# Macaron block: layer-norm normalise and y scaling moved from VectorE to GpSimd, new front/tail step schedule, earlier y-bank evacuation

A Trainium2 kernel in raw Bass, reviewed for correctness before it was run.

## The reference

~~~python
import numpy as np
import jax
import jax.numpy as jnp
def _softmax(x, axis=-1):
    return jax.nn.softmax(x, axis=axis)
def _gelu(x):
    return jax.nn.gelu(x, approximate=True)
def _silu(x):
    return jax.nn.silu(x)
def _sigmoid(x):
    return jax.nn.sigmoid(x)
def _layernorm(x, axis=-1, eps=1e-05):
    m = jnp.mean(x, axis=axis, keepdims=True)
    v = jnp.var(x, axis=axis, keepdims=True)
    return (x - m) / jnp.sqrt(v + eps)
def _scatter_add(tgt, idx, src, axis=0):
    return tgt.at[idx].add(src)
def _segment_sum(src, seg, n):
    return jax.ops.segment_sum(src, seg, n)
kernel_name = 'mk_macaron_d1_jaxref_r8_867f2d'
def setup_inputs(seed: int=0):
    np.random.seed(seed)
    _w = jnp.asarray
    def _L0_attn_setup():
        import jax, jax.numpy as jnp
        import numpy as np
        B, L, D = (2, 256, 128)
        H, HD = (16, 64)
        LD = 32
        key = jax.random.key(seed)
        ks = jax.random.split(key, 6)
        s = lambda fan_in: 1.0 / np.sqrt(fan_in)
        x_bld = jax.random.normal(ks[0], (B, L, D), dtype=jnp.float32)
        Wq = jax.random.normal(ks[1], (D, H, HD), dtype=jnp.float32) * s(D)
        Wkv_down = jax.random.normal(ks[2], (D, LD), dtype=jnp.float32) * s(D)
        Wk_up = jax.random.normal(ks[3], (LD, H, HD), dtype=jnp.float32) * s(LD)
        Wv_up = jax.random.normal(ks[4], (LD, H, HD), dtype=jnp.float32) * s(LD)
        Wout = jax.random.normal(ks[5], (H, HD, D), dtype=jnp.float32) * s(H * HD)
        return {'x_bld': x_bld, 'Wq': Wq, 'Wkv_down': Wkv_down, 'Wk_up': Wk_up, 'Wv_up': Wv_up, 'Wout': Wout}
    _L0_attn_in = _L0_attn_setup()
    def _L0_ffn_setup():
        import jax, jax.numpy as jnp
        import numpy as np
        INT4_QMAX = 7.0
        def simulate_quantize_int4(w):
            scale = jnp.max(jnp.abs(w)) / INT4_QMAX
            q = jnp.clip(jnp.round(w / scale), -8.0, 7.0)
            return q * scale
        key = jax.random.key(seed)
        k_x, k_w, k_bias, k_a, k_b = jax.random.split(key, 5)
        d_in, features, rank = (128, 128, 16)
        x = jax.random.normal(k_x, (4, 1024, d_in), dtype=jnp.float32)
        kernel = jax.random.normal(k_w, (d_in, features), dtype=jnp.float32)
        bias = jax.random.normal(k_bias, (features,), dtype=jnp.float32)
        a = jax.random.normal(k_a, (d_in, rank), dtype=jnp.float32) * (1.0 / np.sqrt(d_in))
        b = jax.random.normal(k_b, (rank, features), dtype=jnp.float32) * 0.01
        return {'x': x, 'kernel': kernel, 'bias': bias, 'a': a, 'b': b}
    _L0_ffn_in = _L0_ffn_setup()
    _d = {'L0_attn_x_bld': _L0_attn_in['x_bld'], 'L0_attn_Wq': _L0_attn_in['Wq'], 'L0_attn_Wkv_down': _L0_attn_in['Wkv_down'], 'L0_attn_Wk_up': _L0_attn_in['Wk_up'], 'L0_attn_Wv_up': _L0_attn_in['Wv_up'], 'L0_attn_Wout': _L0_attn_in['Wout'], 'L0_ffn_kernel': _L0_ffn_in['kernel'], 'L0_ffn_bias': _L0_ffn_in['bias'], 'L0_ffn_a': _L0_ffn_in['a'], 'L0_ffn_b': _L0_ffn_in['b']}
    _x0 = _d['L0_attn_x_bld']
    _d['L0_attn_x_bld'] = jax.random.normal(jax.random.fold_in(jax.random.key(seed), 1), (16, 512, 128), dtype=_x0.dtype)
    del _x0
    return _d
def reference(L0_attn_x_bld, L0_attn_Wq, L0_attn_Wkv_down, L0_attn_Wk_up, L0_attn_Wv_up, L0_attn_Wout, L0_ffn_kernel, L0_ffn_bias, L0_ffn_a, L0_ffn_b):
    def _L0_attn_ref(x_bld, Wq, Wkv_down, Wk_up, Wv_up, Wout):
        import jax, jax.numpy as jnp
        import numpy as np
        B, L, D = (2, 256, 128)
        H, HD = (16, 64)
        LD = 32
        q_blhd = jnp.einsum('bld,dhk->blhk', x_bld, Wq)
        latent_bll = jnp.einsum('bld,dc->blc', x_bld, Wkv_down)
        k_blhd = jnp.einsum('blc,chk->blhk', latent_bll, Wk_up)
        v_blhd = jnp.einsum('blc,chk->blhk', latent_bll, Wv_up)
        attn = jnp.einsum('bqhd,bkhd->bhqk', q_blhd, k_blhd) / jnp.sqrt(jnp.asarray(HD, dtype=x_bld.dtype))
        l = x_bld.shape[1]
        mask = (jnp.arange(l)[None, :] <= jnp.arange(l)[:, None])[None, None]
        neg_inf = jnp.finfo(attn.dtype).min
        attn = jax.nn.softmax(jnp.where(mask, attn, neg_inf), axis=-1)
        y_blhd = jnp.einsum('bhqk,bkhd->bqhd', attn, v_blhd)
        return jnp.einsum('bqhd,hdo->bqo', y_blhd, Wout)
    def _L0_ffn_ref(x, kernel, bias, a, b):
        import jax, jax.numpy as jnp
        import numpy as np
        INT4_QMAX = 7.0
        def simulate_quantize_int4(w):
            scale = jnp.max(jnp.abs(w)) / INT4_QMAX
            q = jnp.clip(jnp.round(w / scale), -8.0, 7.0)
            return q * scale
        w = simulate_quantize_int4(kernel)
        y = jnp.einsum('bsd,df->bsf', x, w) + bias
        lora = jnp.einsum('bsr,rf->bsf', jnp.einsum('bsd,dr->bsr', x, a), b)
        return y + lora
    x = L0_attn_x_bld
    x = x + 0.5 * _L0_ffn_ref(_layernorm(x, axis=-1), L0_ffn_kernel, L0_ffn_bias, L0_ffn_a, L0_ffn_b)
    x = x + _L0_attn_ref(_layernorm(x, axis=-1), L0_attn_Wq, L0_attn_Wkv_down, L0_attn_Wk_up, L0_attn_Wv_up, L0_attn_Wout)
    x = x + 0.5 * _L0_ffn_ref(_layernorm(x, axis=-1), L0_ffn_kernel, L0_ffn_bias, L0_ffn_a, L0_ffn_b)
    return x
_drawn_inputs = setup_inputs
def setup_inputs(seed=0):
    import zlib
    import numpy as np
    out = dict(_drawn_inputs(seed))
    spreads = {}
    factors = {'L0_ffn_a': 8.0, 'L0_ffn_b': 8.0}
    for name, (base, spread) in spreads.items():
        noise = np.random.default_rng([zlib.crc32(name.encode()), seed]).standard_normal(out[name].shape)
        drawn = base * np.exp(spread * noise) if base else spread * noise
        out[name] = jnp.asarray(drawn.astype(out[name].dtype))
    for name, factor in factors.items():
        out[name] = (out[name] * factor).astype(out[name].dtype)
    return out
~~~

## The kernel before

This version passed the check below.

~~~python
from contextlib import ExitStack
import concourse.bass as bass
from concourse import mybir
F32 = mybir.dt.float32
F32R = mybir.dt.float32r
ALU = mybir.AluOpType
ACT = mybir.ActivationFunctionType
AX = mybir.AxisListType
P = 128
B, L, D = 16, 512, 128
H, HD, LD = 16, 64, 32
RANK = 16
TT = L // P
HG = P // LD
G = H // HG
EPS = 1e-5
QMAX = 7.0
MASKED = -3.0e38
ROUND = 1.5 * 2.0 ** 23
KS = 3 * LD
KM = KS + 1
F_UNITS = 9
HALF = H // 2
RING = 3
MAX_TILES = HALF * TT
A_DELAY = 6
A_ORDER = ([(0, i) for i in range(MAX_TILES)] + [(1, i) for i in range(A_DELAY)] + [(0, None)]
           + [(1, i) for i in range(A_DELAY, MAX_TILES)] + [(1, None)])
A_UNITS = len(A_ORDER)
A_TURNS = A_UNITS // RING
MAX_T = [A_ORDER.index((half, None)) for half in range(2)]
T_UNITS = 3
STEPS = G * TT
SCORES = STEPS * HG
DMA = 16
Q_DMAS = 3 * HG
def wait_batch(eng, sem, t, off, per, k):
    if isinstance(t, int):
        if t * per + off * per + k > 0:
            eng.wait_ge(sem, t * per + off * per + k)
    else:
        eng.wait_ge(sem, t * per + (off * per + k))
def nth(par):
    return DMA // 2, DMA - DMA // 2 * par
def units_of(s):
    first, n = 2, STEPS - 2
    return [] if s < first else list(range((s - first) * (A_UNITS - 1) // n, (s - first + 1) * (A_UNITS - 1) // n))
FRONT_AT = [2, 3, 5, 7, 8, 10, 12, 13, 14]
TAIL_AT = [6, 9, 11]
LAG = 2
BUFS = 4
def macaron_block(nc, x, wq, wkv_down, wk_up, wv_up, wout, ffn_w, ffn_bias, ffn_a, ffn_b, out):
    ctx = ExitStack()
    with ctx:
        def sb(name, shape, dt=F32):
            return ctx.enter_context(nc.sbuf_tensor(name, shape, dt))
        def sem(name):
            return ctx.enter_context(nc.semaphore(name))
        x_tiles = x.rearrange("b (i p) d -> b p i d", p=P)
        out_tiles = out.rearrange("b (i p) d -> b p i d", p=P)
        wq_in = sb("wq_in", [P, H * HD])
        wk_in = sb("wk_in", [LD, H * HD])
        wv_in = sb("wv_in", [LD, H * HD])
        wout_in = sb("wout_in", [P, H // 2, D])
        wkv3 = sb("wkv3", [P, 3, LD])
        ffn_in = sb("ffn_in", [P, D])
        a_in = sb("a_in", [P, RANK])
        b_in = sb("b_in", [RANK, D])
        half_bias = sb("half_bias", [P, D])
        identity = sb("identity", [P, P])
        ones = sb("ones", [P, P])
        neg_half = sb("neg_half", [P, TT])
        group_ones = sb("group_ones", [P, G, LD])
        corner = sb("corner", [P, L])
        wq_t = sb("wq_t", [P, H // 2, D])
        wk_t = sb("wk_t", [P, H // 2, LD])
        wv_t = sb("wv_t", [P, H // 2, LD])
        a_t = sb("a_t", [RANK, P])
        w_query = sb("w_query", [P, H // 2, 2, LD])
        w_out = sb("w_out", [P, G, D])
        w_ffn = sb("w_ffn", [P, D])
        absmax = sb("absmax", [P, 4])
        quant = sb("quant", [P, 2, D])
        x_in = sb("x_in", [P, 2, TT, D])
        xb = sb("xb", [P, TT, D])
        x1 = sb("x1", [P, 2, TT, D])
        x1_back = sb("x1_back", [P, TT, D])
        x2 = sb("x2", [P, TT, D])
        x2b = sb("x2b", [P, TT, D])
        x3 = sb("x3", [P, TT, D])
        f_stats = sb("f_stats", [P, 2, TT, 6])
        f_mv = sb("f_mv", [P, 2, TT, 2])
        f_var = sb("f_var", [P, 2, TT])
        f_rstd = sb("f_rstd", [P, 2, TT])
        t_stats = sb("t_stats", [P, TT, 6])
        t_mv = sb("t_mv", [P, TT, 2])
        t_var = sb("t_var", [P, TT])
        t_rstd = sb("t_rstd", [P, TT])
        xn = sb("xn", [P, TT, D])
        xn_t = sb("xn_t", [P, L])
        xn3 = sb("xn3", [P, TT, D])
        xn3_t = sb("xn3_t", [P, L])
        q_high = sb("q_high", [P, G, L], F32R)
        q_low = sb("q_low", [P, G, L], F32R)
        lat_staged = sb("lat_staged", [P, TT, LD])
        keys_staged = sb("keys_staged", [KS, L], F32R)
        q_stack = [sb(f"q_stack{i}", [KM, H, L], F32R) for i in range(2)]
        keys = [sb(f"keys{i}", [KM, L], F32R) for i in range(2)]
        lat = [sb(f"lat{i}", [P, TT, LD]) for i in range(2)]
        maxima = sb("maxima", [P, H * TT])
        max_t = [sb(f"max_t{i}", [HALF * TT, P], F32R) for i in range(2)]
        probs = [sb(f"probs{i}", [P, HG, L]) for i in range(BUFS)]
        den = sb("den", [P, L])
        den_inv = sb("den_inv", [P, L])
        y_sb = sb("y_sb", [P, G, L])
        y_norm = sb("y_norm", [P, G, L])
        banks = [ctx.enter_context(nc.psum_tensor(f"bank{i}", [P, L], F32)) for i in range(8)]
        ring, (aux, score0, score1, y_bank, den_bank) = banks[:RING], banks[RING:]
        scores = [score0, score1]
        w_loaded = sem("w_loaded")
        const_made = sem("const_made")
        w_pe = sem("w_pe")
        w_dve = sem("w_dve")
        w_chain = sem("w_chain")
        x_loaded = [sem("x_loaded0"), sem("x_loaded1")]
        xb_made = sem("xb_made")
        f_dve = sem("f_dve")
        f_moments = sem("f_moments")
        f_pool = sem("f_pool")
        f_rstd_made = sem("f_rstd_made")
        f_normed = sem("f_normed")
        f_full = sem("f_full")
        f_free = sem("f_free")
        qh_made = sem("qh_made")
        kh_made = sem("kh_made")
        x1_saved = [sem("x1_saved0"), sem("x1_saved1")]
        x1_loaded = sem("x1_loaded")
        q_stacked = [sem("q_stacked0"), sem("q_stacked1")]
        keys_landed = sem("keys_landed")
        lat_landed = sem("lat_landed")
        a_full = sem("a_full")
        a_free = [sem(f"a_free{i}") for i in range(RING)]
        max_landed = [sem("max_landed0"), sem("max_landed1")]
        s_full = sem("s_full")
        exp_done = sem("exp_done")
        p_ready = sem("p_ready")
        pv_done = sem("pv_done")
        y_free = sem("y_free")
        den_free = sem("den_free")
        den_made = sem("den_made")
        y_normed = sem("y_normed")
        t_dve = sem("t_dve")
        t_moments = sem("t_moments")
        t_pool = sem("t_pool")
        t_rstd_made = sem("t_rstd_made")
        x2b_made = sem("x2b_made")
        t_normed = sem("t_normed")
        t_full = sem("t_full")
        t_free = sem("t_free")
        out_stored = sem("out_stored")
        waits_passed = sem("waits_passed")
        def wait_batch_alone(eng, sem, t, off, per, k):
            wait_batch(eng, sem, t, off, per, k)
            eng.sem_inc(waits_passed, 1)
        def stages(t):
            known = isinstance(t, int)
            return [not known or 0 <= t + off < B for off in (0, 1, 2, -1)]
        LOOP_FROM, LOOP_TO = 2, B - 4
        def rounds(eng, one_round):
            for t in range(-2, LOOP_FROM):
                one_round(t, t % 2)
            with eng.Fori(LOOP_FROM, LOOP_TO, 2) as t:
                one_round(t, 0)
                one_round(t + 1, 1)
            for t in range(LOOP_TO, B + 1):
                one_round(t, t % 2)
        block = ctx.enter_context(nc.Block())
        @block.sync
        def _(sp):
            for dst, src in (
                (wq_in[:], wq.rearrange("d h k -> d (h k)")),
                (wk_in[:], wk_up.rearrange("c h k -> c (h k)")),
                (wv_in[:], wv_up.rearrange("c h k -> c (h k)")),
                (wout_in[:], wout.rearrange("(g e) k o -> (e k) g o", e=2)),
                (ffn_in[:], ffn_w), (a_in[:], ffn_a), (b_in[:], ffn_b),
                (wkv3[:, 0, :], wkv_down), (wkv3[:, 1, :], wkv_down), (wkv3[:, 2, :], wkv_down),
                (half_bias[:], ffn_bias.rearrange("(o f) -> o f", o=1).broadcast_to([P, D])),
            ):
                sp.dma_start(dst, src).then_inc(w_loaded, DMA)
            sp.dma_start(x_in[:, 0], x_tiles[0]).then_inc(x_loaded[0], DMA)
            def one_round(t, par):
                attend, top, prep, end = stages(t)
                def place_max(half):
                    wait_batch_alone(sp, a_free[MAX_T[half] % RING], t, 1 - half, A_TURNS, MAX_T[half] // RING + 1)
                    dst = q_stack[(1 + half + par) % 2][KS:KM, half * HALF:(half + 1) * HALF, :]
                    sp.dma_start(dst.rearrange("o h (i q) -> o (h i) q", q=P).bitcast(F32),
                                 max_t[half][:].bitcast(F32)).then_inc(max_landed[half], DMA)
                if attend:
                    place_max(1)
                if top:
                    wait_batch_alone(sp, f_free, t, 1, F_UNITS, 9)
                    wait_batch_alone(sp, pv_done, t, -1, STEPS, STEPS)
                    sp.dma_start(lat[1 - par][:], lat_staged[:]).then_inc(lat_landed, DMA)
                if end:
                    wait_batch_alone(sp, x1_saved[1 - par], t, -1, *nth(1 - par))
                    wait_batch_alone(sp, t_free, t, -2, T_UNITS, 1)
                    sp.dma_start(x1_back[:], out_tiles[t - 1]).then_inc(x1_loaded, DMA)
                if not isinstance(t, int) or t + 3 < B:
                    wait_batch_alone(sp, f_normed, t, 1, 2, 1)
                    wait_batch_alone(sp, xb_made, t, 1, 1, 1)
                    sp.dma_start(x_in[:, 1 - par], x_tiles[t + 3]).then_inc(x_loaded[1 - par], DMA)
                if prep:
                    wait_batch_alone(sp, f_free, t, 2, F_UNITS, 2)
                    sp.dma_start(out_tiles[t + 2], x1[:, par]).then_inc(x1_saved[par], DMA)
                if end:
                    wait_batch_alone(sp, t_free, t, -1, T_UNITS, 3)
                    sp.dma_start(out_tiles[t - 1], x3[:]).then_inc(out_stored, DMA)
                def stack_queries(half):
                    wait_batch_alone(sp, f_free, t, 2, F_UNITS, 3 + 2 * (half + 1))
                    wait_batch_alone(sp, s_full, t, 0, SCORES, SCORES // 2 * (half + 1))
                    g0 = 2 * half
                    for e in range(HG):
                        for part, src in enumerate((q_high, q_high, q_low)):
                            dst = q_stack[par][part * LD:(part + 1) * LD, g0 * HG:(g0 + 2) * HG, :]
                            dst = dst.rearrange("c (g e) l -> c g e l", e=HG)[:, :, e, :]
                            sp.dma_start(dst.bitcast(F32), src[e * LD:(e + 1) * LD, g0:g0 + 2, :].bitcast(F32)).then_inc(q_stacked[half], DMA)
                if prep:
                    stack_queries(0)
                if top:
                    place_max(0)
                if prep:
                    wait_batch_alone(sp, f_free, t, 2, F_UNITS, 8)
                    wait_batch_alone(sp, s_full, t, 0, SCORES, SCORES)
                    sp.dma_start(keys[par][0:KS, :].bitcast(F32), keys_staged[:].bitcast(F32)).then_inc(keys_landed, DMA)
                    stack_queries(1)
            rounds(sp, one_round)
            sp.wait_ge(out_stored, DMA * B)
            for saved in x1_saved:
                sp.wait_ge(saved, DMA * B // 2)
        @block.gpsimd
        def _(pool):
            nc.gpsimd.memset(identity[:], 0.0).then_inc(const_made, 1)
            nc.gpsimd.memset(ones[:], 1.0).then_inc(const_made, 1)
            nc.gpsimd.memset(neg_half[:], -0.5).then_inc(const_made, 1)
            nc.gpsimd.memset(corner[:], 0.0).then_inc(const_made, 1)
            nc.gpsimd.memset(group_ones[:], 0.0).then_inc(const_made, 1)
            pool.wait_ge(const_made, 7)
            nc.gpsimd.affine_select(out=identity[:], in_=identity[:], compare_op=ALU.not_equal, fill=1.0, base=0,
                                    pattern=[[-1, P]], channel_multiplier=1).then_inc(const_made, 1)
            nc.gpsimd.affine_select(out=corner[:, L - P:], in_=corner[:, L - P:], compare_op=ALU.is_ge, fill=MASKED, base=0,
                                    pattern=[[-1, P]], channel_multiplier=1).then_inc(const_made, 1)
            for g in range(G):
                nc.gpsimd.memset(group_ones[:, g, g::G], 1.0).then_inc(const_made, 1)
                pool.wait_ge(const_made, 10 + g)
            pool.wait_ge(w_dve, 1)
            def one_round(t, par):
                attend, top, prep, end = stages(t)
                def rstd(moments, per, k, off, mv, var, out_, chain, done):
                    wait_batch_alone(pool, moments, t, off, per, k)
                    nc.gpsimd.tensor_scalar(var, mv, EPS, None, ALU.add).then_inc(chain, 1)
                    wait_batch(pool, chain, t, off, per, k)
                    nc.gpsimd.tensor_tensor(out_, var, neg_half[:], ALU.pow).then_inc(done, 1)
                for s in range(STEPS):
                    if prep and s == 0:
                        wait_batch(pool, x_loaded[par], t, 2, *nth(par))
                        wait_batch(pool, f_free, t, 1, F_UNITS, 2)
                        nc.gpsimd.tensor_tensor(xb[:], x_in[:, par], half_bias[:, None, :].broadcast_to([P, TT, D]),
                                                ALU.add).then_inc(xb_made, 1)
                        rstd(f_moments, 2, 1, 2, f_mv[:, 0, :, 1], f_var[:, 0], f_rstd[:, 0], f_pool, f_rstd_made)
                    if attend:
                        n = min(P, L)
                        wait_batch_alone(pool, exp_done, t, 0, SCORES, HG * (s + 1))
                        diag = probs[s % BUFS][:, :, 0:n]
                        nc.gpsimd.affine_select(out=diag, in_=diag, compare_op=ALU.is_ge, fill=0.0, base=0,
                                                pattern=[[0, HG], [1, n]], channel_multiplier=-1).then_inc(p_ready, 1)
                    if end and s == 7:
                        rstd(t_moments, 1, 1, -1, t_mv[:, :, 1], t_var[:], t_rstd[:], t_pool, t_rstd_made)
                    if prep and s == 4:
                        rstd(f_moments, 2, 2, 2, f_mv[:, 1, :, 1], f_var[:, 1], f_rstd[:, 1], f_pool, f_rstd_made)
                    if end and s == 8:
                        wait_batch(pool, t_free, t, -1, T_UNITS, 1)
                        nc.gpsimd.tensor_tensor(x2b[:], x2[:], half_bias[:, None, :].broadcast_to([P, TT, D]),
                                                ALU.add).then_inc(x2b_made, 1)
            rounds(pool, one_round)
        @block.scalar
        def _(act):
            def one_round(t, par):
                attend, top, prep, end = stages(t)
                def read_max(half):
                    v = MAX_T[half]
                    wait_batch(act, a_full, t, 1 - half, A_UNITS, v + 1)
                    wait_batch(act, max_landed[half], t, 1 - half, DMA, 0)
                    nc.scalar.activation(max_t[half][:], ring[v % RING][0:MAX_TILES, 0:P], ACT.Copy,
                                         scale=-1.0).then_inc(a_free[v % RING], 1)
                def exp(s, e):
                    n = L - P * (s % TT)
                    u = HG * s + e
                    wait_batch(act, s_full, t, 0, SCORES, u + 1)
                    if e == 0:
                        wait_batch(act, pv_done, t, 0, STEPS, s - BUFS + 1)
                    nc.scalar.activation(probs[s % BUFS][:, e, 0:n], scores[u % 2][:, 0:n], ACT.Exp).then_inc(exp_done, 1)
                def read_y(off, g):
                    wait_batch(act, pv_done, t, off, STEPS, TT * (g + 1))
                    if g == 0:
                        wait_batch(act, y_normed, t, off - 1, G, G)
                    nc.scalar.activation(y_sb[:, g, :], y_bank[:], ACT.Copy).then_inc(y_free, 1)
                for s in range(STEPS):
                    if attend:
                        exp(s, 0)
                    if s == LAG and end:
                        read_y(-1, G - 1)
                        nc.scalar.activation(den[:], den_bank[:], ACT.Copy).then_inc(den_free, 1)
                    if s > LAG and (s - LAG) % TT == 0 and attend:
                        read_y(0, (s - LAG) // TT - 1)
                    if s == 1 and attend:
                        read_max(1)
                    if top and s and MAX_T[0] in units_of(s - 1):
                        read_max(0)
                    if attend:
                        exp(s, 1)
                    if end and s - 1 == TAIL_AT[1]:
                        wait_batch(act, t_full, t, -1, T_UNITS, 2)
                        nc.scalar.activation(xn3_t[:], aux[:], ACT.Copy).then_inc(t_free, 1)
                    if prep and s - 1 in FRONT_AT:
                        u = FRONT_AT.index(s - 1)
                        wait_batch(act, f_full, t, 2, F_UNITS, u + 1)
                        if u in (0, 2):
                            nc.scalar.activation(xn_t[:], aux[:], ACT.Copy).then_inc(f_free, 1)
                        elif 3 <= u < 3 + G:
                            wait_batch(act, q_stacked[(u - 3) // 2], t, 2, Q_DMAS * DMA, 0)
                            nc.scalar.activation(q_high[:, u - 3, :], aux[:], ACT.Copy).then_inc(qh_made, 1)
                        elif u == 3 + G:
                            wait_batch(act, keys_landed, t, 2, DMA, 0)
                            nc.scalar.activation(keys_staged[:], aux[0:KS, :], ACT.Copy).then_inc(kh_made, 1)
                        elif u == 4 + G:
                            wait_batch(act, lat_landed, t, 2, DMA, 0)
                            nc.scalar.activation(lat_staged[:].rearrange("p i c -> p (i c)"), aux[:, 0:TT * LD],
                                                 ACT.Copy).then_inc(f_free, 1)
                    if attend:
                        exp(s, 2)
                        exp(s, 3)
            rounds(act, one_round)
        @block.tensor
        def _(pe):
            pe.wait_ge(w_loaded, 11 * DMA)
            pe.wait_ge(const_made, 9 + G)
            for j in range(H // 2):
                nc.tensor.transpose(ring[j // 4][:, (j % 4) * P:(j % 4 + 1) * P], wq_in[:, j * P:(j + 1) * P], identity[:])
                nc.tensor.transpose(ring[2][:, j * LD:(j + 1) * LD], wk_in[:, j * P:(j + 1) * P], identity[0:LD, 0:LD])
                nc.tensor.transpose(aux[:, j * LD:(j + 1) * LD], wv_in[:, j * P:(j + 1) * P], identity[0:LD, 0:LD])
            nc.tensor.transpose(score0[0:RANK, 0:P], a_in[:], identity[:]).then_inc(w_pe, 1)
            pe.wait_ge(w_dve, 2)
            nc.tensor.transpose(score1[0:1, 0:P], absmax[:, 0:1], identity[:]).then_inc(w_pe, 1)
            nc.tensor.matmul(score0[:, 0:D], a_t[:], b_in[:], start=True, stop=True)
            for odd, (q_bank, o_bank) in enumerate(((ring[2], y_bank), (aux, den_bank))):
                rows = slice(odd * HD, (odd + 1) * HD)
                for j in range(H // 2):
                    e, g = (2 * j + odd) % HG, (2 * j + odd) // HG
                    nc.tensor.matmul(q_bank[:, j * LD:(j + 1) * LD], wq_t[rows, j, :], wk_t[rows, j, :],
                                     start=True, stop=True)
                    last = nc.tensor.matmul(o_bank[e * LD:(e + 1) * LD, g * D:(g + 1) * D], wv_t[rows, j, :],
                                            wout_in[rows, j, :], start=True, stop=True)
            last.then_inc(w_pe, 1)
            pe.wait_ge(w_dve, 3)
            nc.tensor.matmul(score1[:, 0:1], ones[0:1, :], absmax[0:1, 2:3], start=True, stop=True).then_inc(w_pe, 1)
            pe.wait_ge(w_dve, 4)
            def one_round(t, par):
                attend, top, prep, end = stages(t)
                def score(s, e):
                    g, j = divmod(s, TT)
                    u = HG * s + e
                    if e == 0 and j == 0 and g % 2 == 0:
                        wait_batch(pe, max_landed[g // 2], t, 0, DMA, DMA)
                    wait_batch(pe, exp_done, t, 0, SCORES, u - 1)
                    nc.tensor.matmul(scores[u % 2][:, 0:L - P * j], keys[par][:, j * P:(j + 1) * P],
                                     q_stack[par][:, g * HG + e, j * P:L], start=True, stop=True).then_inc(s_full, 1)
                def weigh_latents(off, s):
                    g, j = divmod(s, TT)
                    wait_batch(pe, p_ready, t, off, STEPS, s + 1)
                    if s == 0:
                        wait_batch(pe, lat_landed, t, off, DMA, DMA)
                    if j == 0:
                        wait_batch(pe, y_free, t, off, G, g)
                    for e in range(HG):
                        nc.tensor.matmul(y_bank[e * LD:(e + 1) * LD, j * P:L], lat[(par + off) % 2][:, j, :],
                                         probs[s % BUFS][:, e, 0:L - P * j], start=(j == 0), stop=(j == TT - 1))
                def weigh_ones(off, s):
                    g, j = divmod(s, TT)
                    if s == 0:
                        wait_batch(pe, den_free, t, off, 1, 0)
                    for e in range(HG):
                        last = nc.tensor.matmul(den_bank[e * LD:(e + 1) * LD, j * P:L], group_ones[:, g, :],
                                                probs[s % BUFS][:, e, 0:L - P * j], start=(s == 0), stop=(s == STEPS - 1))
                    last.then_inc(pv_done, 1)
                def max_unit(v):
                    half, i = A_ORDER[v]
                    off, bank = 1, ring[v % RING]
                    if v == MAX_T[1]:
                        off = 0
                    wait_batch(pe, a_free[v % RING], t, off, A_TURNS, v // RING)
                    if i is None:
                        for w in (v - 1, v - 2):
                            wait_batch(pe, a_free[w % RING], t, off, A_TURNS, w // RING + 1)
                        nc.tensor.transpose(bank[0:MAX_TILES, 0:P], maxima[:, half * MAX_TILES:(half + 1) * MAX_TILES],
                                            identity[:]).then_inc(a_full, 1)
                        return
                    if i == 0:
                        wait_batch(pe, q_stacked[half], t, 1, Q_DMAS * DMA, Q_DMAS * DMA)
                        if half == 0:
                            wait_batch(pe, keys_landed, t, 1, DMA, DMA)
                    h, j = half * HALF + i // TT, i % TT
                    nc.tensor.matmul(bank[:, 0:P * (j + 1)], q_stack[1 - par][0:KS, h, j * P:(j + 1) * P],
                                     keys[1 - par][0:KS, 0:P * (j + 1)], start=True, stop=True).then_inc(a_full, 1)
                def front_unit(u):
                    wait_batch(pe, f_free, t, 2, F_UNITS, u)
                    turns = sum(s <= FRONT_AT[u] for s in TAIL_AT)
                    if end:
                        wait_batch(pe, t_free, t, -1, T_UNITS, turns)
                    if u in (0, 2):
                        wait_batch(pe, f_normed, t, 2, 2, 1 + u // 2)
                        for i in range(TT):
                            last = nc.tensor.transpose(aux[:, i * P:(i + 1) * P], xn[:, i, :], identity[:])
                    elif u == 1:
                        for i in range(TT):
                            last = nc.tensor.matmul(aux[:, i * D:(i + 1) * D], xn_t[:, i * P:(i + 1) * P], w_ffn[:],
                                                    start=True, stop=True)
                    elif u < 7:
                        w = w_query[:, 2 * (u - 3):2 * (u - 2)].rearrange("p j e c -> p (j e c)")
                        last = nc.tensor.matmul(aux[:], w, xn_t[:], start=True, stop=True)
                    elif u == 7:
                        last = nc.tensor.matmul(aux[0:KS, :], wkv3[:].rearrange("p r c -> p (r c)"), xn_t[:],
                                                start=True, stop=True)
                    else:
                        for i in range(TT):
                            last = nc.tensor.matmul(aux[:, i * LD:(i + 1) * LD], xn_t[:, i * P:(i + 1) * P],
                                                    wkv3[:, 0, :], start=True, stop=True)
                    last.then_inc(f_full, 1)
                def tail_unit(u):
                    wait_batch(pe, t_free, t, -1, T_UNITS, u)
                    if prep:
                        turns = sum(s < TAIL_AT[u] for s in FRONT_AT)
                        wait_batch(pe, f_free, t, 2, F_UNITS, turns)
                    elif u == 0:
                        pe.wait_ge(f_free, F_UNITS * B)
                    if u == 0:
                        wait_batch(pe, y_normed, t, -1, G, G)
                        for i in range(TT):
                            for g in range(G):
                                last = nc.tensor.matmul(aux[:, i * D:(i + 1) * D], y_norm[:, g, i * P:(i + 1) * P],
                                                        w_out[:, g, :], start=(g == 0), stop=(g == G - 1))
                    elif u == 1:
                        wait_batch(pe, t_normed, t, -1, 1, 1)
                        for i in range(TT):
                            last = nc.tensor.transpose(aux[:, i * P:(i + 1) * P], xn3[:, i, :], identity[:])
                    else:
                        for i in range(TT):
                            last = nc.tensor.matmul(aux[:, i * D:(i + 1) * D], xn3_t[:, i * P:(i + 1) * P], w_ffn[:],
                                                    start=True, stop=True)
                    last.then_inc(t_full, 1)
                for s in range(STEPS):
                    tiles = units_of(s) if top else []
                    off, back = (0, s - LAG) if s >= LAG else (-1, s - LAG + STEPS)
                    weigh = attend if s >= LAG else end
                    if attend:
                        score(s, 0)
                    for v in tiles[:1]:
                        max_unit(v)
                    if attend:
                        score(s, 1)
                    if weigh:
                        weigh_latents(off, back)
                    for v in tiles[1:2]:
                        max_unit(v)
                    if attend:
                        score(s, 2)
                    for v in tiles[2:4]:
                        max_unit(v)
                    if weigh:
                        weigh_ones(off, back)
                    if attend:
                        score(s, 3)
                        if s == 0:
                            max_unit(MAX_T[1])
                    for v in tiles[4:]:
                        max_unit(v)
                    if end and s in TAIL_AT:
                        tail_unit(TAIL_AT.index(s))
                    if prep and s in FRONT_AT:
                        front_unit(FRONT_AT.index(s))
            rounds(pe, one_round)
        @block.vector
        def _(dve):
            nc.vector.memset(keys[0][KS:KM, :].bitcast(F32), 1.0).then_inc(const_made, 1)
            nc.vector.memset(keys[1][KS:KM, :].bitcast(F32), 1.0).then_inc(const_made, 1)
            dve.wait_ge(w_loaded, 11 * DMA)
            nc.vector.tensor_scalar(half_bias[:], half_bias[:], 0.5, None, ALU.mult).then_inc(w_dve, 1)
            nc.vector.tensor_reduce(absmax[:, 0:1], ffn_in[:], AX.X, ALU.max, apply_absolute_value=True)
            dve.wait_ge(w_pe, 1)
            for i in range(2):
                nc.vector.tensor_copy(wq_t[:, i * 4:(i + 1) * 4, :].rearrange("p j d -> p (j d)"), ring[i][:])
            nc.vector.tensor_copy(wk_t[:].rearrange("p j c -> p (j c)"), ring[2][:, 0:H // 2 * LD])
            nc.vector.tensor_copy(wv_t[:].rearrange("p j c -> p (j c)"), aux[:, 0:H // 2 * LD])
            nc.vector.tensor_copy(a_t[:], score0[0:RANK, 0:P]).then_inc(w_dve, 1)
            dve.wait_ge(w_pe, 2)
            chain = [0]
            def link(ins):
                chain[0] += 1
                ins.then_inc(w_chain, 1)
                dve.wait_ge(w_chain, chain[0])
            link(nc.vector.tensor_reduce(absmax[0:1, 1:2], score1[0:1, 0:P], AX.X, ALU.max))
            nc.vector.tensor_scalar(absmax[0:1, 2:3], absmax[0:1, 1:2], 1.0 / QMAX, None, ALU.mult).then_inc(w_dve, 1)
            dve.wait_ge(w_pe, 3)
            for odd, (q_bank, o_bank) in enumerate(((ring[2], y_bank), (aux, den_bank))):
                nc.vector.tensor_scalar(w_query[:, :, odd, :], q_bank[:, 0:H // 2 * LD].rearrange("p (j c) -> p j c", c=LD),
                                        HD ** -0.5, None, ALU.mult)
                for e in (odd, odd + 2):
                    rows = slice(e * LD, (e + 1) * LD)
                    nc.vector.tensor_copy(w_out[rows].rearrange("p g o -> p (g o)"), o_bank[rows, :])
            dve.wait_ge(w_pe, 4)
            link(nc.vector.tensor_copy(absmax[:, 3:4], score1[:, 0:1]))
            link(nc.vector.reciprocal(absmax[:, 1:2], absmax[:, 3:4]))
            link(nc.vector.tensor_scalar(quant[:, 0], ffn_in[:], absmax[:, 1:2], ROUND, ALU.mult, ALU.add))
            link(nc.vector.tensor_scalar(quant[:, 1], quant[:, 0], -ROUND, QMAX, ALU.add, ALU.min))
            link(nc.vector.tensor_scalar(quant[:, 0], quant[:, 1], -QMAX - 1.0, absmax[:, 3:4], ALU.max, ALU.mult))
            link(nc.vector.tensor_tensor(quant[:, 1], score0[:, 0:D], quant[:, 0], ALU.add))
            nc.vector.tensor_scalar(w_ffn[:], quant[:, 1], 0.5, None, ALU.mult).then_inc(w_dve, 1)
            def one_round(t, par):
                attend, top, prep, end = stages(t)
                def moments(src, stats, mv, chain, per, k, off, done):
                    for i in range(TT):
                        last = nc.vector.bn_stats(stats[:, i, :], src[:, i, :])
                    last.then_inc(chain, 1)
                    wait_batch_alone(dve, chain, t, off, per, k)
                    for i in range(TT):
                        last = nc.vector.bn_aggr(mv[:, i, :], stats[:, i, :])
                    last.then_inc(done, 1)
                def normalise(dst, src, mv, rstd):
                    for i in range(TT):
                        last = nc.vector.tensor_scalar(dst[:, i, :], src[:, i, :], mv[:, i, 0:1], rstd[:, i:i + 1],
                                                       ALU.subtract, ALU.mult)
                    return last
                def max_unit(v):
                    half, i = A_ORDER[v]
                    if i is None:
                        return
                    h, j = half * HALF + i // TT, i % TT
                    n = P * (j + 1)
                    wait_batch_alone(dve, a_full, t, 1, A_UNITS, v + 1)
                    bank = ring[v % RING][:, 0:n]
                    nc.vector.tensor_tensor_reduce(out=bank, in0=bank, in1=corner[:, L - n:],
                                                   scale=1.0, scalar=MASKED, op0=ALU.add, op1=ALU.max,
                                                   accum_out=maxima[:, h * TT + j:h * TT + j + 1]).then_inc(a_free[v % RING], 1)
                def invert(k):
                    if k == 0:
                        wait_batch(dve, den_free, t, -1, 1, 1)
                    part = slice(k * L // 2, (k + 1) * L // 2)
                    nc.vector.reciprocal(den_inv[:, part], den[:, part]).then_inc(den_made, 1)
                def spread(g):
                    if g == 0:
                        wait_batch_alone(dve, den_made, t, -1, 2 + G, 2)
                    nc.vector.stream_shuffle(y_norm[:, g, :], den_inv[:], [g] * LD).then_inc(den_made, 1)
                def scale_y(g):
                    wait_batch(dve, den_made, t, -1, 2 + G, 3 + g)
                    if g == 0:
                        wait_batch(dve, y_free, t, -1, G, G)
                    nc.vector.tensor_tensor(y_norm[:, g, :], y_sb[:, g, :], y_norm[:, g, :],
                                            ALU.mult).then_inc(y_normed, 1)
                for s in range(STEPS):
                    tiles = units_of(s) if top else []
                    for v in tiles[:2]:
                        max_unit(v)
                    if end:
                        if s in (LAG, LAG + 1):
                            invert(s - LAG)
                        elif s == LAG + 2:
                            spread(0)
                            spread(1)
                        elif s == LAG + 3:
                            scale_y(0)
                            scale_y(1)
                        elif s == TAIL_AT[0] + 1:
                            wait_batch(dve, t_full, t, -1, T_UNITS, 1)
                            wait_batch(dve, x1_loaded, t, -1, DMA, DMA)
                            nc.vector.tensor_tensor(x2[:].rearrange("p i d -> p (i d)"), aux[:],
                                                    x1_back[:].rearrange("p i d -> p (i d)"), ALU.add).then_inc(t_free, 1)
                            wait_batch(dve, t_free, t, -1, T_UNITS, 1)
                            moments(x2, t_stats, t_mv, t_dve, 1, 1, -1, t_moments)
                        elif s == TAIL_AT[1]:
                            wait_batch(dve, t_rstd_made, t, -1, 1, 1)
                            normalise(xn3, x2, t_mv, t_rstd).then_inc(t_normed, 1)
                        elif s == TAIL_AT[2] + 1:
                            wait_batch(dve, t_full, t, -1, T_UNITS, 3)
                            wait_batch(dve, x2b_made, t, -1, 1, 1)
                            wait_batch(dve, out_stored, t, -1, DMA, 0)
                            nc.vector.tensor_tensor(x3[:].rearrange("p i d -> p (i d)"), aux[:],
                                                    x2b[:].rearrange("p i d -> p (i d)"), ALU.add).then_inc(t_free, 1)
                    for v in tiles[2:4]:
                        max_unit(v)
                    if end and s == LAG + 2:
                        spread(2)
                        spread(3)
                    if end and s == LAG + 3:
                        scale_y(2)
                        scale_y(3)
                    if prep:
                        if s == 0:
                            wait_batch(dve, x_loaded[par], t, 2, *nth(par))
                            moments(x_in[:, par], f_stats[:, 0], f_mv[:, 0], f_dve, 2, 1, 2, f_moments)
                        if s == 1:
                            wait_batch(dve, f_rstd_made, t, 2, 2, 1)
                            wait_batch(dve, f_full, t, 1, F_UNITS, 3)
                            normalise(xn, x_in[:, par], f_mv[:, 0], f_rstd[:, 0]).then_inc(f_normed, 1)
                        if s == FRONT_AT[1] + 1:
                            wait_batch(dve, f_full, t, 2, F_UNITS, 2)
                            wait_batch(dve, xb_made, t, 2, 1, 1)
                            wait_batch(dve, x1_saved[par], t, 0, *nth(par))
                            nc.vector.tensor_tensor(x1[:, par].rearrange("p i d -> p (i d)"), aux[:],
                                                    xb[:].rearrange("p i d -> p (i d)"), ALU.add).then_inc(f_free, 1)
                            wait_batch(dve, f_free, t, 2, F_UNITS, 2)
                            moments(x1[:, par], f_stats[:, 1], f_mv[:, 1], f_dve, 2, 2, 2, f_moments)
                        if s == FRONT_AT[2]:
                            wait_batch(dve, f_rstd_made, t, 2, 2, 2)
                            normalise(xn, x1[:, par], f_mv[:, 1], f_rstd[:, 1]).then_inc(f_normed, 1)
                        if s - 1 in FRONT_AT[3:3 + G]:
                            g = FRONT_AT.index(s - 1) - 3
                            wait_batch(dve, qh_made, t, 2, G, g + 1)
                            nc.vector.tensor_tensor(q_low[:, g, :], aux[:], q_high[:, g, :].bitcast(F32),
                                                    ALU.subtract).then_inc(f_free, 1)
                        if s == FRONT_AT[3 + G] + 1:
                            wait_batch(dve, kh_made, t, 2, 1, 1)
                            low = keys_staged[LD:2 * LD, :]
                            nc.vector.tensor_tensor(low, aux[LD:2 * LD, :], low.bitcast(F32),
                                                    ALU.subtract).then_inc(f_free, 1)
                    for v in tiles[4:]:
                        max_unit(v)
            rounds(dve, one_round)
_INS = ['L0_attn_x_bld', 'L0_attn_Wq', 'L0_attn_Wkv_down', 'L0_attn_Wk_up', 'L0_attn_Wv_up', 'L0_attn_Wout',
        'L0_ffn_kernel', 'L0_ffn_bias', 'L0_ffn_a', 'L0_ffn_b']
_OUTS = [((16, 512, 128), 'float32')]
def kernel(**inputs):
    import numpy as _np
    import concourse.bacc as _bacc
    from concourse import mybir as _mybir
    from concourse.bass_utils import run_bass_kernel_spmd as _run
    nc = _bacc.Bacc("TRN2", target_bir_lowering=False, num_devices=1)
    arrays, args = {}, []
    for name in _INS:
        a = _np.ascontiguousarray(inputs[name])
        arrays[f"in_{name}_dram"] = a
        args.append(nc.dram_tensor(f"in_{name}_dram", a.shape, _mybir.dt.from_np(a.dtype), kind="ExternalInput").ap())
    for i, (shape, dtype) in enumerate(_OUTS):
        dt = _mybir.dt.from_np(_np.dtype(dtype))
        args.append(nc.dram_tensor(f"out_{i}_dram", shape, dt, kind="ExternalOutput").ap())
    macaron_block(nc, *args)
    r = _run(nc, [arrays], core_ids=[0])
    got = tuple(r.results[0][f"out_{i}_dram"] for i in range(len(_OUTS)))
    return got[0]
~~~

## The change

The change takes elementwise work off the VectorE queue: the three `normalise` passes and the four `scale_y` products now run on GpSimd, and the PE slots of the front and tail units are shifted to fit. A new semaphore `y_full`, raised by the last latent matmul of each group, lets ScalarE drain `y_bank` before the denominator matmuls of that step. ScalarE then waits on `y_normed` one group at a time instead of for the whole batch. On VectorE the projection and residual work moves ahead of the later max tiles.

~~~diff
--- before.py
+++ after.py
@@ -44,10 +44,10 @@
     return DMA // 2, DMA - DMA // 2 * par
 def units_of(s):
     first, n = 2, STEPS - 2
     return [] if s < first else list(range((s - first) * (A_UNITS - 1) // n, (s - first + 1) * (A_UNITS - 1) // n))
-FRONT_AT = [2, 3, 5, 7, 8, 10, 12, 13, 14]
-TAIL_AT = [6, 9, 11]
+FRONT_AT = [1, 2, 5, 6, 8, 9, 11, 13, 14]
+TAIL_AT = [7, 10, 12]
 LAG = 2
 BUFS = 4
 def macaron_block(nc, x, wq, wkv_down, wk_up, wv_up, wout, ffn_w, ffn_bias, ffn_a, ffn_b, out):
     ctx = ExitStack()
@@ -144,8 +144,9 @@
         s_full = sem("s_full")
         exp_done = sem("exp_done")
         p_ready = sem("p_ready")
         pv_done = sem("pv_done")
+        y_full = sem("y_full")
         y_free = sem("y_free")
         den_free = sem("den_free")
         den_made = sem("den_made")
         y_normed = sem("y_normed")
@@ -259,26 +260,49 @@
                     wait_batch_alone(pool, moments, t, off, per, k)
                     nc.gpsimd.tensor_scalar(var, mv, EPS, None, ALU.add).then_inc(chain, 1)
                     wait_batch(pool, chain, t, off, per, k)
                     nc.gpsimd.tensor_tensor(out_, var, neg_half[:], ALU.pow).then_inc(done, 1)
+                def normalise(dst, src, mv, rstd_):
+                    for i in range(TT):
+                        last = nc.gpsimd.tensor_scalar(dst[:, i, :], src[:, i, :], mv[:, i, 0:1], rstd_[:, i:i + 1],
+                                                       ALU.subtract, ALU.mult)
+                    return last
+                def scale_y(g):
+                    wait_batch(pool, den_made, t, -1, 2 + G, 3 + g)
+                    if g == 0:
+                        wait_batch(pool, y_free, t, -1, G, G)
+                    nc.gpsimd.tensor_tensor(y_norm[:, g, :], y_sb[:, g, :], y_norm[:, g, :], ALU.mult).then_inc(y_normed, 1)
                 for s in range(STEPS):
                     if prep and s == 0:
-                        wait_batch(pool, x_loaded[par], t, 2, *nth(par))
+                        rstd(f_moments, 2, 1, 2, f_mv[:, 0, :, 1], f_var[:, 0], f_rstd[:, 0], f_pool, f_rstd_made)
+                        wait_batch_alone(pool, f_full, t, 1, F_UNITS, 3)
+                        wait_batch_alone(pool, f_rstd_made, t, 2, 2, 1)
+                        normalise(xn, x_in[:, par], f_mv[:, 0], f_rstd[:, 0]).then_inc(f_normed, 1)
                         wait_batch(pool, f_free, t, 1, F_UNITS, 2)
                         nc.gpsimd.tensor_tensor(xb[:], x_in[:, par], half_bias[:, None, :].broadcast_to([P, TT, D]),
                                                 ALU.add).then_inc(xb_made, 1)
-                        rstd(f_moments, 2, 1, 2, f_mv[:, 0, :, 1], f_var[:, 0], f_rstd[:, 0], f_pool, f_rstd_made)
+                    if prep and s == FRONT_AT[1] + 2:
+                        rstd(f_moments, 2, 2, 2, f_mv[:, 1, :, 1], f_var[:, 1], f_rstd[:, 1], f_pool, f_rstd_made)
+                        wait_batch_alone(pool, f_full, t, 2, F_UNITS, 1)
+                        wait_batch_alone(pool, f_rstd_made, t, 2, 2, 2)
+                        normalise(xn, x1[:, par], f_mv[:, 1], f_rstd[:, 1]).then_inc(f_normed, 1)
+                    if end and s == LAG + 3:
+                        scale_y(0)
+                        scale_y(1)
+                    if end and s == LAG + 4:
+                        scale_y(2)
+                        scale_y(3)
+                    if end and s == TAIL_AT[0] + 2:
+                        rstd(t_moments, 1, 1, -1, t_mv[:, :, 1], t_var[:], t_rstd[:], t_pool, t_rstd_made)
+                        wait_batch_alone(pool, t_rstd_made, t, -1, 1, 1)
+                        normalise(xn3, x2, t_mv, t_rstd).then_inc(t_normed, 1)
                     if attend:
                         n = min(P, L)
                         wait_batch_alone(pool, exp_done, t, 0, SCORES, HG * (s + 1))
                         diag = probs[s % BUFS][:, :, 0:n]
                         nc.gpsimd.affine_select(out=diag, in_=diag, compare_op=ALU.is_ge, fill=0.0, base=0,
                                                 pattern=[[0, HG], [1, n]], channel_multiplier=-1).then_inc(p_ready, 1)
-                    if end and s == 7:
-                        rstd(t_moments, 1, 1, -1, t_mv[:, :, 1], t_var[:], t_rstd[:], t_pool, t_rstd_made)
-                    if prep and s == 4:
-                        rstd(f_moments, 2, 2, 2, f_mv[:, 1, :, 1], f_var[:, 1], f_rstd[:, 1], f_pool, f_rstd_made)
-                    if end and s == 8:
+                    if end and s == TAIL_AT[1]:
                         wait_batch(pool, t_free, t, -1, T_UNITS, 1)
                         nc.gpsimd.tensor_tensor(x2b[:], x2[:], half_bias[:, None, :].broadcast_to([P, TT, D]),
                                                 ALU.add).then_inc(x2b_made, 1)
             rounds(pool, one_round)
@@ -299,20 +323,17 @@
                     if e == 0:
                         wait_batch(act, pv_done, t, 0, STEPS, s - BUFS + 1)
                     nc.scalar.activation(probs[s % BUFS][:, e, 0:n], scores[u % 2][:, 0:n], ACT.Exp).then_inc(exp_done, 1)
                 def read_y(off, g):
-                    wait_batch(act, pv_done, t, off, STEPS, TT * (g + 1))
-                    if g == 0:
-                        wait_batch(act, y_normed, t, off - 1, G, G)
+                    wait_batch(act, y_full, t, off, G, g + 1)
+                    wait_batch(act, y_normed, t, off - 1, G, g + 1)
                     nc.scalar.activation(y_sb[:, g, :], y_bank[:], ACT.Copy).then_inc(y_free, 1)
                 for s in range(STEPS):
                     if attend:
                         exp(s, 0)
                     if s == LAG and end:
-                        read_y(-1, G - 1)
+                        wait_batch(act, pv_done, t, -1, STEPS, STEPS)
                         nc.scalar.activation(den[:], den_bank[:], ACT.Copy).then_inc(den_free, 1)
-                    if s > LAG and (s - LAG) % TT == 0 and attend:
-                        read_y(0, (s - LAG) // TT - 1)
                     if s == 1 and attend:
                         read_max(1)
                     if top and s and MAX_T[0] in units_of(s - 1):
                         read_max(0)
@@ -337,8 +358,13 @@
                             nc.scalar.activation(lat_staged[:].rearrange("p i c -> p (i c)"), aux[:, 0:TT * LD],
                                                  ACT.Copy).then_inc(f_free, 1)
                     if attend:
                         exp(s, 2)
+                    if s == LAG - 1 and end:
+                        read_y(-1, G - 1)
+                    if s >= LAG and (s - LAG + 1) % TT == 0 and attend:
+                        read_y(0, (s - LAG) // TT)
+                    if attend:
                         exp(s, 3)
             rounds(act, one_round)
         @block.tensor
         def _(pe):
@@ -381,10 +407,12 @@
                         wait_batch(pe, lat_landed, t, off, DMA, DMA)
                     if j == 0:
                         wait_batch(pe, y_free, t, off, G, g)
                     for e in range(HG):
-                        nc.tensor.matmul(y_bank[e * LD:(e + 1) * LD, j * P:L], lat[(par + off) % 2][:, j, :],
+                        last = nc.tensor.matmul(y_bank[e * LD:(e + 1) * LD, j * P:L], lat[(par + off) % 2][:, j, :],
                                          probs[s % BUFS][:, e, 0:L - P * j], start=(j == 0), stop=(j == TT - 1))
+                    if j == TT - 1:
+                        last.then_inc(y_full, 1)
                 def weigh_ones(off, s):
                     g, j = divmod(s, TT)
                     if s == 0:
                         wait_batch(pe, den_free, t, off, 1, 0)
@@ -533,13 +561,8 @@
                     wait_batch_alone(dve, chain, t, off, per, k)
                     for i in range(TT):
                         last = nc.vector.bn_aggr(mv[:, i, :], stats[:, i, :])
                     last.then_inc(done, 1)
-                def normalise(dst, src, mv, rstd):
-                    for i in range(TT):
-                        last = nc.vector.tensor_scalar(dst[:, i, :], src[:, i, :], mv[:, i, 0:1], rstd[:, i:i + 1],
-                                                       ALU.subtract, ALU.mult)
-                    return last
                 def max_unit(v):
                     half, i = A_ORDER[v]
                     if i is None:
                         return
@@ -558,14 +581,8 @@
                 def spread(g):
                     if g == 0:
                         wait_batch_alone(dve, den_made, t, -1, 2 + G, 2)
                     nc.vector.stream_shuffle(y_norm[:, g, :], den_inv[:], [g] * LD).then_inc(den_made, 1)
-                def scale_y(g):
-                    wait_batch(dve, den_made, t, -1, 2 + G, 3 + g)
-                    if g == 0:
-                        wait_batch(dve, y_free, t, -1, G, G)
-                    nc.vector.tensor_tensor(y_norm[:, g, :], y_sb[:, g, :], y_norm[:, g, :],
-                                            ALU.mult).then_inc(y_normed, 1)
                 for s in range(STEPS):
                     tiles = units_of(s) if top else []
                     for v in tiles[:2]:
                         max_unit(v)
@@ -574,54 +591,33 @@
                             invert(s - LAG)
                         elif s == LAG + 2:
                             spread(0)
                             spread(1)
-                        elif s == LAG + 3:
-                            scale_y(0)
-                            scale_y(1)
                         elif s == TAIL_AT[0] + 1:
                             wait_batch(dve, t_full, t, -1, T_UNITS, 1)
                             wait_batch(dve, x1_loaded, t, -1, DMA, DMA)
                             nc.vector.tensor_tensor(x2[:].rearrange("p i d -> p (i d)"), aux[:],
                                                     x1_back[:].rearrange("p i d -> p (i d)"), ALU.add).then_inc(t_free, 1)
                             wait_batch(dve, t_free, t, -1, T_UNITS, 1)
                             moments(x2, t_stats, t_mv, t_dve, 1, 1, -1, t_moments)
-                        elif s == TAIL_AT[1]:
-                            wait_batch(dve, t_rstd_made, t, -1, 1, 1)
-                            normalise(xn3, x2, t_mv, t_rstd).then_inc(t_normed, 1)
                         elif s == TAIL_AT[2] + 1:
                             wait_batch(dve, t_full, t, -1, T_UNITS, 3)
                             wait_batch(dve, x2b_made, t, -1, 1, 1)
                             wait_batch(dve, out_stored, t, -1, DMA, 0)
                             nc.vector.tensor_tensor(x3[:].rearrange("p i d -> p (i d)"), aux[:],
                                                     x2b[:].rearrange("p i d -> p (i d)"), ALU.add).then_inc(t_free, 1)
-                    for v in tiles[2:4]:
-                        max_unit(v)
-                    if end and s == LAG + 2:
-                        spread(2)
-                        spread(3)
-                    if end and s == LAG + 3:
-                        scale_y(2)
-                        scale_y(3)
                     if prep:
                         if s == 0:
                             wait_batch(dve, x_loaded[par], t, 2, *nth(par))
                             moments(x_in[:, par], f_stats[:, 0], f_mv[:, 0], f_dve, 2, 1, 2, f_moments)
-                        if s == 1:
-                            wait_batch(dve, f_rstd_made, t, 2, 2, 1)
-                            wait_batch(dve, f_full, t, 1, F_UNITS, 3)
-                            normalise(xn, x_in[:, par], f_mv[:, 0], f_rstd[:, 0]).then_inc(f_normed, 1)
                         if s == FRONT_AT[1] + 1:
                             wait_batch(dve, f_full, t, 2, F_UNITS, 2)
                             wait_batch(dve, xb_made, t, 2, 1, 1)
                             wait_batch(dve, x1_saved[par], t, 0, *nth(par))
                             nc.vector.tensor_tensor(x1[:, par].rearrange("p i d -> p (i d)"), aux[:],
                                                     xb[:].rearrange("p i d -> p (i d)"), ALU.add).then_inc(f_free, 1)
                             wait_batch(dve, f_free, t, 2, F_UNITS, 2)
                             moments(x1[:, par], f_stats[:, 1], f_mv[:, 1], f_dve, 2, 2, 2, f_moments)
-                        if s == FRONT_AT[2]:
-                            wait_batch(dve, f_rstd_made, t, 2, 2, 2)
-                            normalise(xn, x1[:, par], f_mv[:, 1], f_rstd[:, 1]).then_inc(f_normed, 1)
                         if s - 1 in FRONT_AT[3:3 + G]:
                             g = FRONT_AT.index(s - 1) - 3
                             wait_batch(dve, qh_made, t, 2, G, g + 1)
                             nc.vector.tensor_tensor(q_low[:, g, :], aux[:], q_high[:, g, :].bitcast(F32),
@@ -630,8 +626,13 @@
                             wait_batch(dve, kh_made, t, 2, 1, 1)
                             low = keys_staged[LD:2 * LD, :]
                             nc.vector.tensor_tensor(low, aux[LD:2 * LD, :], low.bitcast(F32),
                                                     ALU.subtract).then_inc(f_free, 1)
+                    for v in tiles[2:4]:
+                        max_unit(v)
+                    if end and s == LAG + 2:
+                        spread(2)
+                        spread(3)
                     for v in tiles[4:]:
                         max_unit(v)
             rounds(dve, one_round)
 _INS = ['L0_attn_x_bld', 'L0_attn_Wq', 'L0_attn_Wkv_down', 'L0_attn_Wk_up', 'L0_attn_Wv_up', 'L0_attn_Wout',
~~~

## The check

The check is the build for the chip, then a run in the instruction-level simulator with its race detector on. The run must end, and the outputs must be finite and agree with the reference within bounds. The ways it can end:

A. it passes
B. a data race: two accesses to the same memory (SBUF, PSUM or DRAM) that nothing orders, a PSUM bank conflict among them
C. a semaphore race: a wait that different increments can meet, or an increment or clear that is not ordered with a wait and can change what the wait sees
D. deadlock or hang: instructions wait on each other for ever, whether the build finds the cycle, the simulator stops, or the run times out
E. NaN or inf turns up in an output or on the way
F. wrong values: finite, but they differ from the reference by more than the check allows
G. a read of memory that was never written or still holds another tile's data, or an access out of bounds
H. the build refuses the kernel: no space, an operand or instruction that the hardware rules do not allow, or a check of the builder such as low-precision accumulation
I. the chip stops the program with an error

## The review, before the run

Constants: `STEPS`=16, `SCORES`=64, `A_UNITS`=66, `F_UNITS`=9, `T_UNITS`=3. PE order in a round is F0@1, F1@2, F2@5, F3@6, T0@7, F4@8, F5@9, T1@10, F6@11, T2@12, F7@13, F8@14.

**`aux` bank.** The two lists are disjoint, and the `turns` sums follow them.
- T0 waits for `f_free` 4, T1 for 6, T2 for 7.
- F4 and F5 wait for `t_free` 1, F6 for 2, F7 and F8 for 3.
- The consumers move with the lists: DVE x1 at 3, `q_low` at 7, 9, 10 and 12, keys at 14, x2 at 8, x3 at 13. ACT copies fall at 2, 6, 7, 9, 10, 12, 14, 15 and 11. All are at most 15, and the DVE `elif` values stay distinct.

**`y_bank` / `y_sb`.**
- `y_full` rises once per group (`j == TT - 1`), 4 per batch, matching `y_full, t, off, G, g + 1`.
- `read_y` runs at ACT steps 5, 9 and 13 for g=0..2, and at step 1 of the next round for g=3. That gives 4 `y_free` per batch in group order.
- PE's next write at j=0 still waits `y_free ... g`.
- Overwriting `y_sb[:, g]` waits `y_normed` g+1 of the previous batch. For g=3 the wait is on batch t-2 as seen from that round, which is correct.
- `den` is overwritten at step 2. The earlier `y_normed` wait covers the old reads through `spread(0)`, which itself waited for both inverts.

**`xn`, `xn3`.**
- The first normalise waits `f_full, t, 1, F_UNITS, 3` (F2 of the previous batch read `xn`). The second waits `f_full` 1 of its own batch.
- `xn3` has no explicit wait for PE, but `t_moments` follows DVE's wait on T0, which follows the previous T1.

**`x_in`.** The Pool wait on `x_loaded` is gone. `f_moments` comes from DVE after DVE waited on the load, so order holds transitively. The refill DMA still waits `f_normed` and `xb_made`.

**`f_mv`, `t_mv`, `x1`, `x2`.** These gain Pool readers. DVE's next write of `f_mv[:, 0]` comes after its step-3 wait on `f_full` 2, and F0 waited on `f_normed`. `t_mv` and `x2` are protected by DVE's `t_full` 3 wait at step 13 and by `x2b_made`.

**`y_norm`.** DVE shuffles, Pool multiplies after `den_made` 3+g, PE reads after `y_normed` 4. The next shuffle follows DVE's `t_full` 1 wait.

**Same-engine hazards on Pool.** Var to pow keeps its chain wait, and pow to normalise waits `f_rstd_made` or `t_rstd_made`. Four `tensor_scalar`s share one increment on the last. Pool completes in order per core, so this suffices.

**Deadlock.** The tightest new loop is ACT step 5 waiting for Pool's `scale_y(0)`.
- That needs Pool's step 4: `f_moments` 2 from DVE step 3, from F1 at PE step 2, from ACT step 2.
- It also needs `spread(0)` at DVE step 4, which needs PE step 4 tiles and ACT's `den` copy at step 2.
- Pool's affine at step 4 needs only `exp_done` 20. Nothing depends on `exp(5,3)`.
- `y_full` for g=0 is issued before `score(5,2)`, so ACT reaches it.
- T0 at step 7 needs Pool step 6, which needs `exp_done` 24, released after `scale_y(0)`.

**DVE reorder.** A step has at most 5 max tiles. Indices 2, 3 and 4 on PE need only earlier steps' tiles or indices 0 and 1, which DVE handles before the prep block. Unit 38 needs 36 and 37, also already done.

**SP.** It blocks on `t_free` 3 until DVE step 13, one step later than before. `stack_queries` and `place_max(0)` feed only later rounds.

**Edge rounds.** At t=0 the `y_normed` value is not positive and is skipped. At t=16 only `end` work runs, and `read_y(-1, 3)` still pairs with `y_full`.

**Operands and numerics.** Everything moved to Pool reads and writes SBUF only, which the PSUM page of the Trainium skill requires of GpSimd. ALU operations and dtypes are unchanged, and no uninitialised bytes are newly read.

Least trust: the new Pool `normalise`, whose first three instructions carry no increment and whose input load is ordered only transitively. Both close on inspection.

A 86%, B 5%, C 2%, D 3%, E 0.5%, F 1%, G 0.5%, H 1.5%, I 0.5%.

Forecast: A

## The result

The version passed the check.

## Which parts matter

Each of these was run through the same check:

- the change without its part at lines 263 to 280 (from `for s in range(STEPS):`) of the kernel before: deadlocked ("DeadlockException: Deadlock detected! / simulate(): machine quiescent with 30 timeline(s) still parked — deadlock: /   core 0 I-1356: parked on SemWait { wait: SyncWait { sync_type: semaphore, id: 113, ant_name: Some("f_full"), wait_mode: sem_ge_imm, wait_value: Some(1), wait_reg: None }, receive_overhead_ns: 8 }")
- the change without its part at lines 303 to 341 (from `wait_batch(act, pv_done, t, off, STEPS, TT * (g + 1))`) of the kernel before: passed the check

## Why

The version passed the build and the simulator with its race detector on. The two partial runs test only whether a part is needed. The orderings below are read from the code.

**Supply of `f_normed`, `t_normed`, `y_normed`.** VectorE no longer raises these; only the new GpSimd code does.
- The run without the GpSimd part deadlocked, and that part is the only remaining producer of `f_normed`.
- In the first round (t=-2), PE's front unit 0 waits at `wait_batch(pe, f_normed, t, 2, 2, 1 + u // 2)` for 1 before its transposes. Only after them would it raise `f_full`.
- ScalarE's wait for `f_full` 1 stands before its first `xn_t` copy. In that variant it is the only wait on `f_full` with value 1, so it fits the printed `f_full`, `Some(1)`. The tool names no engine.

**GpSimd's place in the cycle.** ScalarE's `read_y(0, 0)` runs at step 5, after `exp(s, 2)` and before `exp(s, 3)`. Once a previous batch exists, it waits for that batch's first `y_normed`.
- GpSimd's `scale_y(0)` is also at step 5 (`s == LAG + 3`), ahead of that step's `affine_select`. The select waits for `exp_done` 24, which includes `exp(5, 3)`.
- `scale_y(0)` itself needs `den_made` 3, from VectorE step 4, and `y_free` of the previous batch, complete after ScalarE step 1. Nothing leads back to `exp(5, 3)`.
- Not run: with `scale_y(0)` after that `affine_select`, or one step later, ScalarE would stop before `exp(5, 3)` and GpSimd at `exp_done` 24, each holding the other.

**`y_bank` and `y_sb`.** `if j == TT - 1: last.then_inc(y_full, 1)` gives four increments per batch, matched by `y_full, t, off, G, g + 1`.
- PE's first write of the next group waits for `y_free`.
- `y_normed, t, off - 1, G, g + 1` keeps ScalarE from overwriting `y_sb[:, g]` before the older product has read it.
- The run without the ScalarE part passed. There `pv_done` guards `y_bank`, the single `y_normed` wait at g=0 asks for all four products, and `y_full` has no waiter. Correctness therefore does not need the earlier evacuation.

**`den`.** `read_y` no longer waits for `pv_done`, so the copy has its own `wait_batch(act, pv_done, t, -1, STEPS, STEPS)`. It matters most in the last round: no score is computed there, and `y_full` rises before the last `weigh_ones`. Without that wait the copy could meet PE's writes to `den_bank` (not run).

**`xn`.** The first GpSimd normalise waits for `f_full, t, 1, F_UNITS, 3`, so the previous batch's second transpose has finished. The second waits for `f_full` 1 of its own batch. The `f_moments` wait ahead of each already implies the same order: VectorE raises the first after its `qh_made` waits for the previous batch, and the second after its wait for `f_full` 2 of the same batch.

**`x_in`.** The direct load wait is gone. VectorE waits for `x_loaded`, then computes the moments; GpSimd waits for `f_moments`. The refill still waits for both `f_normed` and `xb_made`.

**`aux`.** T0, T1 and T2 wait for `f_free` 4, 6 and 7. F4 and F5 wait for `t_free` 1, F6 for 2, F7 and F8 for 3. The counts come from the two lists, and the consuming steps on ScalarE and VectorE use the same lists.

The evidence does not test the new step numbers, the VectorE reorder or any single wait alone. It shows no timing.

## On a chip

The pass leaves speed on a chip open: the Trainium skill's "GPSIMD Engine Reference" measures two-input elementwise work about twice as slow there as on VectorE and names SBUF interface contention between the two, and no time is shown. For order, that page says consecutive GpSimd instructions are no barrier between its cores; in the code the moved work reads each statistic on the partition where it was written and waits on a semaphore first. No run on a chip is shown.

## The review in hindsight

The forecast was right. The deciding step was "The tightest new loop is ACT step 5 waiting for Pool's `scale_y(0)`", followed back through `f_moments`, `spread(0)` and `exp_done` 20 until no wait led to `exp(5,3)`. Counting `y_full` at four per batch, and the `turns` values for `aux`, closed the other main risks.

Two places were left short. Under "These gain Pool readers" it names `x1` but gives no closing line for `x1` or for `f_mv[:, 1]`. The order exists: front unit 2 waits for the second `f_normed`, and VectorE's later `q_low` work follows PE units issued after it, before either buffer is written again.

For `den` it treats only the old readers. It does not say what orders the copy against the last `weigh_ones`, which is the added `pv_done` wait at step `LAG`. Neither gap hides a fault.

## What to carry to other kernels

When work moves from one engine to another, list every semaphore the old engine raised and find its new producer: here, leaving out the receiving engine's part left `f_normed` without one and the program deadlocked. Check what the receiving engine may touch and whether its own instructions are ordered; the GPSIMD page says that engine cannot access PSUM and that consecutive instructions are no barrier between its cores. Separate the parts that correctness needs from those that only shift work: the earlier evacuation of `y_bank` could be left out and the check still passed.
